# A change to a kernel

A Trainium2 kernel in raw Bass. Each change is traced through the code before it is run; then its result is given, and at the end why.

## The inputs

The reference program's inputs, by name, type and shape:

~~~text
x: float32 [4, 512, 256]
ctx_1024: float32 [4, 512, 256]
g_xattn: float32 [1]
g_ffn: float32 [1]
L0_xattn_Wq: float32 [256, 256]
L0_xattn_bq: float32 [256]
L0_xattn_Wk: float32 [256, 256]
L0_xattn_bk: float32 [256]
L0_xattn_Wv: float32 [256, 256]
L0_xattn_bv: float32 [256]
L0_xattn_Wo: float32 [256, 256]
L0_xattn_bo: float32 [256]
L0_ffn_w_router: float32 [256, 8]
L0_ffn_fc1_w: float32 [8, 256, 512]
L0_ffn_fc2_w: float32 [8, 256, 256]
L0_ffn_gate_w: float32 [256, 512]
L0_ffn_up_w: float32 [256, 512]
L0_ffn_down_w: float32 [512, 256]
~~~

## The kernel

This version passes the check below. Parts that the changes do not touch are left out, as marked.

~~~python
from contextlib import ExitStack
import concourse.bass as bass
from concourse import mybir
P = 128
ALU = mybir.AluOpType
# ... lines 6 to 12 stand in the diff
                   w_router, fc1_w, fc2_w, gate_w, up_w, down_w, out):
    B, S, D = x.shape
    H = 16
    DK = D // H
    T = B * S
    NT = T // P
    TB = S // P
    DC = D // P
    E = fc1_w.shape[0]
    I2 = fc1_w.shape[2]
    IE = I2 // 2
    ISH = gate_w.shape[1]
    IC = ISH // P
# ... lines 26 to 34 stand in the diff
    VS = DK + 1
    VROW = (H - 1) * VS + VW
    UR = 32
    UP = P // UR
# ... lines 39 to 41 left out
    SLOTS = WHOLE + MIXED
    UN = 3
    FIRST_MIXED = 2 * UN
    MIXED_AT = [FIRST_MIXED + UN * m for m in range(MIXED)]
# ... lines 46 to 53 stand in the diff
    SPARE = -(-(UP * SLOTS - 2 * T // UR) // UP)
    ROWS = E * CAP + SPARE * P
    DT = D + 2
    slot_x = nc.dram_tensor("slot_x", (ROWS, DT), F32, kind="Internal").ap()
    token_y = nc.dram_tensor("token_y", (2 * T + SLOTS * P, D), F32, kind="Internal").ap()
    with ExitStack() as stack:
        def sb(name, shape, dt=F32):
            return stack.enter_context(nc.sbuf_tensor(name, shape, dt))
        def sem(name):
            return stack.enter_context(nc.semaphore(name))
        def sems(name, n):
            return [sem(f"{name}{i}") for i in range(n)]
        ident = sb("ident", [P, P])
        before = sb("before", [P, P])
        ones = sb("ones", [P, P])
        W = {n: sb(f"w_{n}", [P, DC, D]) for n in "qkvo"}
# ... lines 70 to 73 left out
        wdown = sb("wdown", [P, IC, D])
        fc2 = sb("fc2", [P, IE // P, E, D])
        bias_qk = sb("bias_qk", [P, 2, DC])
        bias_sc = sb("bias_sc", [P, 2, DC])
        bv_col = sb("bv_col", [P, DC])
        bv_wide = sb("bv_wide", [P, DC, P])
        bo_row = sb("bo_row", [P, D])
        tg_bo = sb("tg_bo", [P, D])
        gates = sb("gates", [P, 2])
        tg = sb("tg", [P, 2])
        X = sb("X", [P, NT, D])
        CH = sb("CH", [P, NT, DT])
        ZERO = sb("ZERO", [P, DT])
        stats = sb("stats", [P, NT, 6])
        mv = sb("mv", [P, NT, 2])
# ... lines 89 to 94 stand in the diff
        R4 = sb("R4", [P, NT * VROW + 1024])
        PS = stack.enter_context(nc.psum_tensor("PS", [P, 8, 512], F32))
        fc1 = R3[:, :].rearrange("p (c e n) -> p c e n", c=DC, e=E)
# ... lines 98 to 113 stand in the diff
        SCALES = W["v"][:, :, :].rearrange("p c d -> p (c d)")
        CTX = CH[:, :, :].rearrange("p t d -> p (t d)")[:, 24:24 + TURNED // 2 * S].rearrange("p (n s) -> p n s", s=S)
        LAST = W["k"][:, :, :].rearrange("p c d -> p (c d)").rearrange("p (q w) -> p q w", q=TB)
        CTT = R4[:, 0:512]
        H2T = R1[:, 0:4096].rearrange("p (c n) -> p c n", c=DC)
        SG = R2[:, 4096:5120].rearrange("p (s n) -> p s n", s=2)
        HS = R1[:, 4096:8192].rearrange("p (s c n) -> p s c n", s=2, c=IC)
# ... lines 121 to 127 left out
        FU2 = R1[:, 4096:6144].rearrange("p (g c n) -> p g c n", g=UP, c=IE // P)
        GA = R3[:, :].rearrange("p (t k d) -> p t k d", t=NT, k=2)
# ... lines 130 to 170 left out
        w_in = {n: sem(f"w_in_{n}") for n in ("q", "k", "v", "o", "router", "shared", "fc1", "fc2", "bias", "small")}
        x_in = sems("x_in", B)
        ct_in = sems("ct_in", 2)
        const_ready, consts, units_io = sem("const_ready"), sem("consts"), sem("units_io")
        fu1_dve, fu1_act, fu2_dve, fu2_act = (sem(n) for n in ("fu1_dve", "fu1_act", "fu2_dve", "fu2_act"))
        scaled = sem("scaled")
        ln_stats, ln_mv, ln_ve, ln_rstd = sem("ln_stats"), sem("ln_mv"), sem("ln_ve"), sem("ln_rstd")
# ... lines 178 to 185 stand in the diff
        va_ones = sem("va_ones")
        ld_group = sems("ld_group", NG)
        kones = sem("kones")
        smax_done, max_ready = sem("smax_done"), sem("max_ready")
        mt_done, m1_ready, m2_ready = sem("mt_done"), sem("m1_ready"), sem("m2_ready")
        m_in = sems("m_in", 2)
        st_done, exp_done, pv_done, ot_ready = sem("st_done"), sem("exp_done"), sem("pv_done"), sem("ot_ready")
        ot_t, rden_ready, ctx_ready = sem("ot_t"), sem("rden_ready"), sem("ctx_ready")
        ctx_in, den_in, scale_out = sems("ctx_in", 2), sems("den_in", 2), sems("scale_out", 2)
        scale_ready, scale_in, ctx_scaled = sem("scale_ready"), sems("scale_in", 2), sem("ctx_scaled")
        ct_t, wo_done, x1_ready = (sem(n) for n in ("ct_t", "wo_done", "x1_ready"))
        ctt_ready, h2t_ready = sems("ctt_ready", DC), sems("h2t_ready", DC)
        wr_zero, lt_done, lt_ready = sem("wr_zero"), sem("lt_done"), sem("lt_ready")
        tg_bo_ready, x_biased = sem("tg_bo_ready"), sem("x_biased")
        h2_ready, h2_t, lg_done, lg_ready = (sem(n) for n in ("h2_ready", "h2_t", "lg_done", "lg_ready"))
        dve_route, chosen, ranked, placed = sem("dve_route"), sem("chosen"), sem("ranked"), sem("placed")
        counted, table_ready, gap_ready, exp_sc = sem("counted"), sem("table_ready"), sem("gap_ready"), sem("exp_sc")
        tokens_in, token_of, dest_ready, combined = (sem(n) for n in ("tokens_in", "token_of", "dest_ready", "combined"))
        zero_ready, zero_out, padded, scattered = sem("zero_ready"), sem("zero_out"), sem("padded"), sem("scattered")
        gu_done, silu_ready, hs_ready, down_done, base_ready = (sem(n) for n in ("gu_done", "silu_ready", "hs_ready", "down_done", "base_ready"))
        xg_in = sems("xg_in", UN)
        xg_t, xgt_ready, h1_done, se_ready, he_ready, he1 = (sem(n) for n in ("xg_t", "xgt_ready", "h1_done", "se_ready", "he_ready", "he1"))
        he_t, het_ready, y_done, y_ready = (sem(n) for n in ("he_t", "het_ready", "y_done", "y_ready"))
        y_out = sems("y_out", UN)
        ga_in = sems("ga_in", B)
        tile_ready, out_done = sem("tile_ready"), sem("out_done")
# ... lines 212 to 220 left out
            return WHOLE + MIXED_AT.index(j) if mixed(j) else WHOLE_AT.index(j)
        def units(m):
            return range(UP * m, UP * (m + 1))
# ... lines 224 to 229 stand in the diff
        OUT_AT = TB + 1
        M2_AT = 2 * TB + 1
        BE = B - 2
# ... lines 233 to 235 left out
        USERS = [("wo", 0, 0), ("wo", 0, 1), ("wo", 1, 0), ("wo", 1, 1), ("h2_t", 0, 0), ("h2_t", 0, 1), ("wo", 2, 0),
# ... lines 237 to 240 left out
        def bank(kind, b, part=0):
            return 3 + USERS.index((kind, b, part)) % 3
# ... lines 243 to 250 left out
        def qk_bank(b, j):
            return 2 + j if b < B - 1 or j < 2 else j - 2
        def smax_bank(n):
            if n < 7:
                return (7, 6)[n % 2]
            if n < 14:
                return (7, 1)[n % 2]
            return (6, 4, 5)[n % 3] if n < EARLY else 3 + n % 3
        def max_user(n):
            users = [m for m in range(n) if smax_bank(m) == smax_bank(n)]
# ... lines 261 to 269 left out
        def _(sp):
            sp.dma_start(CT[:, 0, :, :], ctxT[:, 0:S].rearrange("(c p) n -> p c n", p=P)).then_inc(ct_in[0], 16)
            sp.dma_start(W["k"][:, :, :], WkT.rearrange("(c p) n -> p c n", p=P)).then_inc(w_in["k"], 16)
            sp.dma_start(W["q"][:, :, :], WqT.rearrange("(c p) n -> p c n", p=P)).then_inc(w_in["q"], 16)
            sp.dma_start(CT[:, 1, :, :], ctxT[:, S:2 * S].rearrange("(c p) n -> p c n", p=P)).then_inc(ct_in[1], 16)
            for b in range(1, B):
                if b == 2:
                    sp.wait_ge(x_in[0], 16)
                sp.dma_start(X[:, b * TB:(b + 1) * TB, :], x[b].rearrange("(t p) d -> p t d", p=P)).then_inc(x_in[b], 16)
            sp.dma_start(bv_col[:, :], bv.rearrange("(c p) -> p c", p=P), allow_slow_non_contiguous=True)\
              .then_inc(w_in["small"], 16)
            for t_, src in ((gates[:, 0:1], g_xattn), (gates[:, 1:2], g_ffn), (bo_row[:, :], bo)):
                sp.dma_start(t_, src.partition_broadcast(P)).then_inc(w_in["small"], 16)
            sp.dma_start(W["o"][:, :, :], WoT.rearrange("(c p) n -> p c n", p=P)).then_inc(w_in["o"], 16)
# ... lines 284 to 309 stand in the diff
                sp.dma_start(DENS[:, i % 2, :], OT[i % 2][DK:P:P // G, :].rearrange("j (q n) -> j q n", n=G * TB)).then_inc(den_in[i % 2], 16)
            def store_scale(i):
                sp.wait_ge(scale_ready, i + 1)
                sp.dma_start(r_scr[i].rearrange("j (q n) -> (j q) n", n=G * TB), SCALE[:, i % 2, :]).then_inc(scale_out[i % 2], 16)
            def load_scale(i):
# ... lines 315 to 318 left out
                sp.dma_start(SCALES[64 * (i % 2):64 * (i % 2 + 1), :],
                             r_scr[i].unsqueeze(1).to_broadcast([G, DK, S])).then_inc(scale_in[i % 2], 16)
            def load_expert(e):
                e = slice(e, e + 1)
                for c in range(DC):
                    sp.dma_start(fc1[:, c, e, :], fc1_w[e, c * P:(c + 1) * P, :].rearrange("e p n -> p e n"))\
                      .then_inc(w_in["fc1"], 16)
                for c in range(IE // P):
                    sp.dma_start(fc2[:, c, e, :], fc2_w[e, c * P:(c + 1) * P, :].rearrange("e p n -> p e n"))\
                      .then_inc(w_in["fc2"], 16)
            EXPERTS_AT = {GROUPS - NG: (0,), GROUPS - 2: (1, 2)}
            store_parts(0)
            parts_stored(0)
            load_group(0)
            store_parts(1)
            load_group(1)
            store_parts(2)
            load_group(2)
            load_max(0)
            load_group(3)
            store_parts(3)
            for i in range(GROUPS):
# ... lines 341 to 351 stand in the diff
                    store_scale(i - 2)
                if 0 <= i - 3 < TURNED:
                    load_scale(i - 3)
                if i == GROUPS - NG + 1:
                    for t_, src in ((wgate, gate_w), (wup, up_w), (wdown, down_w)):
                        sp.dma_start(t_[:, :, :], src.rearrange("(c p) n -> p c n", p=P)).then_inc(w_in["shared"], 16)
                    sp.wait_ge(wr_zero, 1)
                    sp.dma_start(wr[:, :, 0:E], w_router.rearrange("(c p) n -> p c n", p=P)).then_inc(w_in["router"], 16)
# ... lines 360 to 410 left out
            for b in range(B):
                sp.dma_start(GA[:, b * TB:(b + 1) * TB, :, :].rearrange("p t k d -> p t (k d)"),
                             token_y[2 * b * S:2 * (b + 1) * S, :].rearrange("(t p k) d -> p t (k d)", p=P, k=2))\
                  .then_inc(ga_in[b], 16)
            for n in range((NT - TB) // 2):
                b, h = divmod(n, 2)
                sp.wait_ge(tile_ready, 2 * n + 2)
                sp.dma_start(out[b, 2 * h * P:2 * (h + 1) * P, :].rearrange("(t p) d -> p t d", p=P),
                             X[:, 2 * n:2 * n + 2, :]).then_inc(out_done, 16)
            for t in range(TB):
                sp.wait_ge(base_ready, 2 * (B - 1) + t + 1)
                sp.dma_start(out[B - 1, t * P:(t + 1) * P, :], X[:, NT - TB + t, :]).then_inc(out_done, 16)
            sp.wait_ge(out_done, 16 * ((NT - TB) // 2 + TB))
        @block.gpsimd
        def _(pool):
            nc.gpsimd.memset(ident[:, :], 0.0).then_inc(const_ready, 1)
            nc.gpsimd.memset(before[:, :], 1.0).then_inc(const_ready, 1)
            nc.gpsimd.memset(ones[:, :], 1.0).then_inc(consts, 1)
            nc.gpsimd.memset(minus_half[:, :], -0.5).then_inc(consts, 1)
            nc.gpsimd.memset(ZERO[:, 0:D], 0.0).then_inc(zero_ready, 1)
            nc.gpsimd.memset(ZERO[:, D:D + 1], 16.0 * T).then_inc(zero_ready, 1)
            nc.gpsimd.memset(ZERO[:, D + 1:DT], -1.0).then_inc(zero_ready, 1)
# ... lines 433 to 450 left out
            pool.wait_ge(consts, 2)
            pool.wait_ge(va_ones, 1)
            def rstd_first(b):
# ... lines 454 to 482 stand in the diff
                nc.gpsimd.tensor_tensor(rstd[:, sl], var_eps[:, sl], minus_half[:, sl], ALU.pow).then_inc(ln_rstd, 1)
                pool.wait_ge(wo_done, 2 * (b + 1))
                nc.gpsimd.iota(CH[:, sl, D], [[2 * P, TB]], base=2 * P * TB * b, channel_multiplier=2,
                               allow_small_or_imprecise_dtypes=True).then_inc(tokens_in, 1)
            def scale_context(n):
# ... lines 488 to 490 left out
                nc.gpsimd.tensor_tensor(CTX[:, n, :], CTX[:, n, :], SCALES, ALU.mult).then_inc(ctx_scaled, 1)
# ... lines 492 to 513 left out
            for t in range(NT):
                nc.gpsimd.tensor_tensor(X[:, t, :], X[:, t, :], tg_bo[:, :], ALU.add).then_inc(x_biased, 1)
            def pack_out(i):
                pool.wait_ge(ot_ready, i + 1)
                for j in range(G):
                    at = G * DK * (i % 2) + DK * j
                    pool.dma_start(CTX[at:at + DK, i // 2, :], OT[i % 2][P // G * j:P // G * j + DK, :]).then_inc(ctx_in[i % 2], 16)
# ... lines 521 to 541 left out
        def _(act):
            act.dma_start(W["v"][:, :, :], WvT.rearrange("(c p) n -> p c n", p=P)).then_inc(w_in["v"], 16)
            act.dma_start(X[:, 0:TB, :], x[0].rearrange("(t p) d -> p t d", p=P)).then_inc(x_in[0], 16)
            for t_, src in ((bias_qk[:, 0, :], bq), (bias_qk[:, 1, :], bk)):
                act.dma_start(t_, src).then_inc(w_in["bias"], 16)
            def v_copy(b, h):
                act.wait_ge(v_done, 2 * b + h + 1)
                at = slice(b * TB + 2 * h, b * TB + 2 * h + 2)
                nc.scalar.copy(VA[:, at, 0:H * VS].rearrange("p t (h w) -> p t h w", w=VS)[:, :, :, 0:DK],
                               PS[:, v_bank(b, h), :].rearrange("p (t h w) -> p t h w", t=2, w=DK)).then_inc(va_ready, 1)
# ... lines 552 to 554 left out
            act.wait_ge(w_in["bias"], 32)
            nc.scalar.activation(bias_sc[:, 0, :], bias_qk[:, 0, :], ACT.Copy, scale=0.25).then_inc(scaled, 1)
            nc.scalar.activation(bias_sc[:, 1, :], bias_qk[:, 1, :], ACT.Copy).then_inc(scaled, 1)
            act.wait_ge(scaled, 2)
            act.wait_ge(w_in["q"], 16)
            for c in range(DC):
                nc.scalar.activation(W["q"][:, c, :], W["q"][:, c, :], ACT.Copy, scale=0.25).then_inc(wq_scaled, 1)
            def xnt_copy(b):
                if b >= 2:
                    act.wait_ge(qk_done, 4 * (b - 1))
                for c in range(DC):
                    act.wait_ge(xt_done, 2 * b + c + 1)
                    nc.scalar.copy(XNT[:, b % 2, c, :], PS[:, c, :]).then_inc(xnt_ready, 1)
            def bias_of(j):
                return bias_sc[:, 1 - j // 2, j % 2:j % 2 + 1]
            def first_part(b, j):
# ... lines 571 to 586 stand in the diff
            for b in range(B):
                if b > 1:
                    for h in range(2):
                        v_copy(b, h)
                first_part(b, 0)
                first_part(b, 1)
                if b + 2 < B:
                    load_context(b + 2)
# ... lines 595 to 614 stand in the diff
                act.wait_ge(pv_done, TB * (i + 1))
                if 2 <= i < TURNED + 2:
                    act.wait_ge(ctx_in[i % 2], G * times(i - 2))
                    act.wait_ge(den_in[i % 2], times(i - 2))
                if i >= TURNED + 2:
                    act.wait_ge(ot_t, i - TURNED - 1)
                nc.scalar.copy(OT[i % 2], PS[:, 6, :]).then_inc(ot_ready, 1)
            def h2t_first(b):
                act.wait_ge(h2_t, 2 * b + 1)
                nc.scalar.copy(H2T[:, 0, b * S:(b + 1) * S], PS[:, bank("h2_t", b, 0), :]).then_inc(h2t_ready[0], 1)
            for i in range(GROUPS):
                for kt in range(TB):
                    for j in range(G):
                        act.wait_ge(st_done, G * (TB * i + kt) + j + 1)
                        if i:
                            act.wait_ge(pv_done, TB * (i - 1) + kt + 1)
                        nc.scalar.activation(PT[:, kt, j, :], PS[:, (G * (TB * i + kt) + j) % 3, :], ACT.Exp).then_inc(exp_done, 1)
                        n = TB * i + kt - TAIL
                        if j == 3 and n in (2, 4):
                            h2t_first(n // 2 - 1)
                        if j == 2 and kt == 0 and i:
                            out_copy(i - 1)
                        if j == 1 and kt == 2 and i + 1 < GROUPS:
# ... lines 638 to 658 left out
            nc.scalar.copy(XGT[:, 0, :], PS[:, 0, 0:D]).then_inc(xgt_ready, 1)
            def hidden_copy(j, u):
                act.wait_ge(he_t, j + 1)
                nc.scalar.copy(HET[:, u, :], PS[:, 4, 0:IE]).then_inc(het_ready, 1)
# ... lines 663 to 665 left out
            def unit_first(m, c):
# ... lines 667 to 671 left out
                for r, g in zip(fu_act, (2, 3)):
                    nc.scalar.copy(FU1[:, g, c:c + 1, :], fc1[:, c, unit_expert(r), :]).then_inc(fu1_act, 1)
            def unit_second(m):
                act.wait_ge(y_done, MIXED_AT[m] - UN + 1)
                for r, g in zip(fu_act, (2, 3)):
                    for c in range(IE // P):
                        nc.scalar.copy(FU2[:, g, c:c + 1, :], fc2[:, c, unit_expert(r), :]).then_inc(fu2_act, 1)
            for j in range(SLOTS):
# ... lines 680 to 683 left out
                if j + 1 < SLOTS:
                    act.wait_ge(xg_t, j + 2)
                    nc.scalar.copy(XGT[:, (u + 1) % UN, :], PS[:, 0, 0:D]).then_inc(xgt_ready, 1)
                if j:
                    hidden_copy(j - 1, (j - 1) % UN)
                m, at = divmod(j - (FIRST_MIXED - UN), UN)
                if 0 <= m < MIXED:
                    if at < DC:
                        unit_first(m, at)
# ... lines 693 to 699 left out
        def _(dve):
            def layernorm(b, n0):
                sl = slice(b * TB, (b + 1) * TB)
                for t in range(TB):
                    nc.vector.bn_stats(stats[:, b * TB + t, :], X[:, b * TB + t, :]).then_inc(ln_stats, 1)
# ... lines 705 to 708 left out
                nc.vector.tensor_scalar(var_eps[:, sl], mv[:, sl, 1], EPS, None, ALU.add).then_inc(ln_ve, 1)
            def normalise(b, n0, dst, ready):
                dve.wait_ge(ln_rstd, n0 + b + 1)
                for t in range(TB):
                    tt = b * TB + t
# ... lines 714 to 725 stand in the diff
                for _ in range(count):
                    one_max(next(early))
            def m_second(i):
                dve.wait_ge(m1_ready, i + 1)
# ... lines 730 to 741 stand in the diff
                normalise(b, 0, lambda t: XN[:, b % 2, t, :], xn_ready)
            def statistics_x(b):
                dve.wait_ge(x_in[b], 16)
# ... lines 745 to 748 left out
            dve.wait_ge(scaled, 2)
# ... lines 750 to 771 left out
            def head_max(s):
                for qt in range(TB):
                    one_max(TB * s + qt)
# ... lines 775 to 779 left out
            def denominators(i):
# ... lines 781 to 784 left out
                nc.vector.reciprocal(rden[:, i % 2, :, :], o[:, :, :, DK]).then_inc(rden_ready, 1)
            def head_out(i):
                dve.wait_ge(rden_ready, i - TURNED + 1)
                o = PS[:, 7, :].rearrange("p (q h w) -> p q h w", q=TB, h=G)
                nc.vector.tensor_tensor(
                    LAST[:, :, (i - TURNED) * G * DK:(i - TURNED + 1) * G * DK].rearrange("p q (h w) -> p q h w", h=G),
                    o[:, :, :, 0:DK], rden[:, i % 2, :, :].unsqueeze(3).to_broadcast([P, TB, G, DK]),
                    ALU.mult).then_inc(ctx_ready, 1)
            def bias_row():
                dve.wait_ge(bo_scaled, 1)
                dve.wait_ge(bvo_done, 1)
                nc.vector.scalar_tensor_tensor(out=tg_bo[:, :], in0=PS[:, 7, 0:D], scalar=tg[:, 0:1], in1=tg_bo[:, :],
                                               op0=ALU.mult, op1=ALU.add).then_inc(tg_bo_ready, 1)
# ... lines 798 to 800 left out
            def residual(b, halves=(0, 1)):
                dve.wait_ge(x_biased, TB * (b + 1))
                for h in halves:
                    dve.wait_ge(wo_done, 2 * b + h + 1)
                    tt = slice(b * TB + 2 * h, b * TB + 2 * h + 2)
                    nc.vector.scalar_tensor_tensor(out=X[:, tt, :], in0=PS[:, bank("wo", b, h), :].rearrange("p (t d) -> p t d", t=2),
                                                   scalar=tg[:, 0:1], in1=X[:, tt, :], op0=ALU.mult, op1=ALU.add)\
# ... lines 808 to 811 left out
            def h2t_second(b):
                dve.wait_ge(h2_t, 2 * b + 2)
                dve.wait_ge(st_done, G * TB * (GROUPS - 1 + b // 2))
                nc.vector.tensor_copy(H2T[:, 1, b * S:(b + 1) * S], PS[:, bank("h2_t", b, 1), :]).then_inc(h2t_ready[1], 1)
# ... lines 816 to 825 left out
            def hidden(b, c):
# ... lines 827 to 830 left out
                nc.vector.tensor_tensor(HS[:, b % 2, c, :], SG[:, n % 2, :], PS[:, gu_bank(n, 1), :], ALU.mult)\
                    .then_inc(hs_ready, 1)
            def shared_out(b, h):
                dve.wait_ge(down_done, 2 * b + h + 1)
                tt = slice(b * TB + 2 * h, b * TB + 2 * h + 2)
                nc.vector.scalar_tensor_tensor(out=X[:, tt, :], in0=PS[:, 6 + h, :].rearrange("p (t d) -> p t d", t=2),
                                               scalar=tg[:, 1:2], in1=X[:, tt, :], op0=ALU.mult, op1=ALU.add)\
                    .then_inc(base_ready, 1)
            def shared_tile(t):
                dve.wait_ge(down_done, 2 * (B - 1) + t + 1)
                nc.vector.scalar_tensor_tensor(out=X[:, NT - TB + t, :], in0=PS[:, down_bank(B - 1, t), 0:D],
                                               scalar=tg[:, 1:2], in1=X[:, NT - TB + t, :], op0=ALU.mult, op1=ALU.add)\
# ... lines 843 to 853 left out
            def choose(b):
                tiles = range(b * TB, (b + 1) * TB)
                sl = slice(b * TB, (b + 1) * TB)
# ... lines 857 to 860 left out
                step(nc.vector.tensor_copy(CH[:, sl, D + 1], ixf[:, sl, 0]))
                step(nc.vector.tensor_tensor(OH[:, sl, :, :], io8[:, :].unsqueeze(1).unsqueeze(1).to_broadcast([P, TB, 2, E]),
                                             ixf[:, sl, :].unsqueeze(3).to_broadcast([P, TB, 2, E]), ALU.is_equal))
                step(nc.vector.tensor_tensor(OHS[:, sl, :], OH[:, sl, 0, :], OH[:, sl, 1, :], ALU.add))
                for t in tiles:
                    ins = nc.vector.tensor_tensor(PRE[:, t + 1, :], PRE[:, t, :], OHS[:, t, :], ALU.add)
# ... lines 867 to 881 left out
            def tabulate():
# ... lines 883 to 886 left out
                nc.vector.tensor_tensor(pad[:, :], PS[0:1, bank("count", 0), 0:E], ecap[0:1, :], ALU.add).then_inc(table_ready, 1)
# ... lines 888 to 898 left out
                nc.vector.scalar_tensor_tensor(out=row[:, :], in0=io40[0:1, :], scalar=float(P), in1=rowf[:, 0:WHOLE],
                                               op0=ALU.mult, op1=ALU.add).then_inc(table_ready, 1)
# ... lines 901 to 905 left out
            def tabulate_units():
# ... lines 907 to 931 left out
                nc.vector.scalar_tensor_tensor(out=unit_row[:, :], in0=rowf[:, :], scalar=taken[0:1, 0:1],
                                               in1=unit_io[:, 1, :], op0=ALU.add, op1=ALU.add).then_inc(table_ready, 1)
# ... lines 934 to 958 left out
            for i in range(GROUPS):
                for kt in range(TB):
# ... lines 961 to 963 left out
                    for qt in range(TB):
# ... lines 965 to 973 left out
                        if TB * kt + qt == M2_AT and i + 1 < GROUPS:
                            m_second(i + 1)
                    tail(TB * i + kt - TAIL)
# ... lines 977 to 1001 left out
            nc.vector.tensor_tensor(sc[:, 0, :], mx8[:, :, 1], mx8[:, :, 0], ALU.subtract).then_inc(gap_ready, 1)
# ... lines 1003 to 1010 left out
            def scales():
                dve.wait_ge(exp_sc, 1)
                step(nc.vector.tensor_scalar(sc[:, 2, :], sc[:, 1, :], 1.0, None, ALU.add))
                step(nc.vector.reciprocal(sc[:, 3, :], sc[:, 2, :]))
                step(nc.vector.tensor_tensor(sc[:, 0, :], sc[:, 1, :], sc[:, 3, :], ALU.mult))
                step(nc.vector.tensor_scalar(scg[:, 0, :], sc[:, 3, :], tg[:, 1:2], None, ALU.mult))
                step(nc.vector.tensor_scalar(scg[:, 1, :], sc[:, 0, :], tg[:, 1:2], None, ALU.mult))
            def slot_result(j):
# ... lines 1019 to 1021 left out
                nc.vector.tensor_copy(YE[:, u, :], PS[:, 5 + u, 0:D]).then_inc(y_ready, 1)
            def destination(j):
                u = j % UN
                dve.wait_ge(xg_in[u], rows_in(j))
                nc.vector.scalar_tensor_tensor(out=destf[:, j:j + 1], in0=XG[:, u, D + 1:DT], scalar=eidf[:, table_column(j):table_column(j) + 1],
                                               in1=XG[:, u, D:D + 1], op0=ALU.not_equal, op1=ALU.add).then_inc(token_of, 1)
# ... lines 1028 to 1047 left out
            for j in range(SLOTS):
                it, u = divmod(j, UN)
                dve.wait_ge(se_ready, j + 1)
                wait(dve, he_t, j - UN + 1)
                nc.vector.tensor_tensor(HE[:, u, :], SE[:, u, :], PS[:, 1 + u, IE:I2], ALU.mult).then_inc(he_ready, 1)
# ... lines 1053 to 1060 left out
                m, at = divmod(j - (FIRST_MIXED - UN), UN)
                if 0 <= m < MIXED:
                    if at < DC:
                        unit_first(m, at)
# ... lines 1065 to 1068 left out
            def combine(t):
                dve.wait_ge(ga_in[t // TB], 16)
                dve.wait_ge(base_ready, 2 * min(t // TB + 1, B - 1))
                nc.vector.scalar_tensor_tensor(out=X[:, t, :], in0=GA[:, t, 0, :], scalar=scg[:, 0, t:t + 1],
                                               in1=X[:, t, :], op0=ALU.mult, op1=ALU.add).then_inc(combined, 1)
                dve.wait_ge(combined, t + 1)
                nc.vector.scalar_tensor_tensor(out=X[:, t, :], in0=GA[:, t, 1, :], scalar=scg[:, 1, t:t + 1],
                                               in1=X[:, t, :], op0=ALU.mult, op1=ALU.add).then_inc(tile_ready, 1)
            tiles = iter(range(NT))
            def combine_next(count):
                for _ in range(count):
# ... lines 1080 to 1091 left out
        def _(pe):
            mm = nc.tensor.matmul
            pe.wait_ge(consts, 1)
            for _ in range(WARM):
                mm(PS[:, 7, 0:P], ones[:, :], ones[:, :], start=True, stop=True)
            pe.wait_ge(consts, 3)
            def rows_transpose(b):
                for c in range(DC):
                    pe.wait_ge(xn_ready, TB * (b + 1))
                    if b:
                        pe.wait_ge(xnt_ready, 2 * b)
                    pe.wait_ge(va_ready, 2 * b if b == B - 1 else 1)
                    for t in range(TB):
# ... lines 1105 to 1115 stand in the diff
                    pe.wait_ge(va_ready, 5)
# ... lines 1117 to 1129 stand in the diff
                if i == 1:
                    pe.wait_ge(tg_bo_ready, 1)
                wait(pe, m2_ready, i)
                if i >= TURNED + 2:
                    pe.wait_ge(ctx_ready, i - TURNED - 1)
                nc.tensor.transpose(PS[0:G * TB, 7, 0:P], nmax[:, i % 2, :], ident[:, :]).then_inc(mt_done, 1)
            early = iter(range(EARLY))
            def early_scores(count):
                for _ in range(count):
                    scores_for_max(next(early))
            def value_rows(b, h, tiles=(0, 1)):
                pe.wait_ge(w_in["v"], 16)
# ... lines 1142 to 1148 left out
                for t in (2 * h + n for n in tiles):
                    for c in range(DC):
                        last = mm(PS[:, v_bank(b, h), (t % 2) * D:(t % 2 + 1) * D], CT[:, b % 2, c, t * P:(t + 1) * P],
                                  W["v"][:, c, :], start=(c == 0), stop=(c == DC - 1))
                    if t % 2:
                        last.then_inc(v_done, 1)
                    early_scores(EARLY_V[b][t])
            def chunk(b, j):
# ... lines 1157 to 1163 stand in the diff
                    pe.wait_ge(max_ready, 14)
                if j < 2:
                    pe.wait_ge(w_in["k"], 16)
# ... lines 1167 to 1169 left out
                for c in range(DC):
                    last = mm(PS[:, qk_bank(b, j), :], w[:, c, (j % 2) * P:(j % 2 + 1) * P], src[:, b % 2, c, :],
# ... lines 1172 to 1197 left out
            def values(i, kt):
                b, g = divmod(i, NG)
                pe.wait_ge(exp_done, G * (TB * i + kt + 1))
                if kt == 0 and i:
                    pe.wait_ge(ot_ready, i)
                if kt == 0 and i == 0:
                    pe.wait_ge(va_ready, 2 * B)
                    pe.wait_ge(max_ready, EARLY)
                for j in range(G):
                    last = mm(PS[32 * j:32 * j + VW, 6, :], VA[:, b * TB + kt, (g * G + j) * VS:(g * G + j) * VS + VW], PT[:, kt, j, :],
                              start=(kt == 0), stop=(kt == TB - 1), tile_position=(0, 32 * j))
                last.then_inc(pv_done, 1)
            def out_transpose(i):
# ... lines 1211 to 1213 left out
                for qt in range(TB):
                    last = nc.tensor.transpose(PS[:, 7, qt * P:(qt + 1) * P], OT[i % 2][:, qt * P:(qt + 1) * P], ident[:, :])
                last.then_inc(ot_t, 1)
            def bank_free(kind, b, part=0):
                n = USERS.index((kind, b, part))
# ... lines 1219 to 1221 left out
                kind, b, part = USERS[n - 3]
                if kind == "ctx_t":
                    pe.wait_ge(ctt_ready[part], 1)
                if kind == "wo":
                    pe.wait_ge(x1_ready, 2 * b + part + 1)
                if kind == "h2_t":
                    pe.wait_ge(h2t_ready[part], b + 1)
                if kind == "router":
                    pe.wait_ge(lg_ready, b + 1)
                if kind == "rank":
# ... lines 1232 to 1238 left out
            def out_projection(b, halves=(0, 1)):
                pe.wait_ge(w_in["o"], 16)
# ... lines 1241 to 1243 left out
                for h in halves:
                    bank_free("wo", b, h)
                    for t in range(2):
                        for c in range(DC):
                            last = mm(PS[:, bank("wo", b, h), t * D:(t + 1) * D],
# ... lines 1249 to 1259 left out
            def router(b):
                pe.wait_ge(w_in["router"], 16)
# ... lines 1262 to 1264 left out
                for t in range(TB):
                    for c in range(DC):
                        last = mm(PS[32 * t:32 * (t + 1), bank("router", b), 0:P], wr[:, c, :],
                                  H2T[:, c, b * S + t * P:b * S + (t + 1) * P],
# ... lines 1269 to 1273 left out
            def rank(b):
                sl = slice(b * TB, (b + 1) * TB)
                at = PS[:, bank("rank", b), 0:TB * E]
                pe.wait_ge(chosen, b + 1)
                bank_free("rank", b)
                mm(at, before[:, :], OHS[:, sl, :].rearrange("p t e -> p (t e)"), start=True, stop=False)
                mm(at, ones[:, :], PRE[:, sl, :].rearrange("p t e -> p (t e)"), start=False, stop=True).then_inc(ranked, 1)
            def bias_product():
                pe.wait_ge(bv_ready, DC)
                pe.wait_ge(w_in["o"], 16)
                pe.wait_ge(m2_ready, 1)
                for c in range(DC):
                    last = mm(PS[:, 7, 0:D], bv_wide[:, c, :], W["o"][:, c, :], start=(c == 0), stop=(c == DC - 1))
# ... lines 1287 to 1306 left out
            early_scores(2)
            pe.wait_ge(consts, 9)
            for i in range(GROUPS):
                b, g = divmod(i, NG)
                pe.wait_ge(m_in[i % 2], 32 * (i // 2 + 1))
                if i < NG:
                    pe.wait_ge(kones, g + 1)
# ... lines 1314 to 1333 stand in the diff
                        values(i, kt - 1)
                    elif i:
                        values(i - 1, TB - 1)
                    if kt == 1 and i > TURNED:
                        out_transpose(i - 1)
                    mx[2]()
                    scores(kt, 3)
                    mx[3]()
                    tail(TB * i + kt - TAIL)
            values(GROUPS - 1, TB - 1)
            def gate_or_up(b, c, k):
                n = IC * b + c
                if k == 0:
                    if n == 0:
                        pe.wait_ge(w_in["shared"], 48)
# ... lines 1349 to 1359 left out
                for d in range(DC):
                    last = mm(PS[:, gu_bank(n, k), :], w[:, d, c * P:(c + 1) * P], H2T[:, d, b * S:(b + 1) * S],
# ... lines 1362 to 1367 left out
            def down_part(b, c, t):
# ... lines 1369 to 1371 left out
                last = mm(PS[:, down_bank(b, t), half * D:(half + 1) * D], HS[:, b % 2, c, t * P:(t + 1) * P],
# ... lines 1373 to 1383 left out
            def count():
                pe.wait_ge(placed, B)
                bank_free("count", 0)
                mm(PS[:, bank("count", 0), 0:E], ones[:, :], PRE[:, NT, :], start=True, stop=True).then_inc(counted, 1)
            assert BE == 2 and IC == 4
# ... lines 1389 to 1417 left out
            pe.wait_ge(w_in["fc1"], 16 * DC * E)
            pe.wait_ge(w_in["fc2"], 16 * (IE // P) * E)
# ... lines 1420 to 1442 left out
            def first_product(j):
# ... lines 1444 to 1446 left out
                if mixed(j):
# ... lines 1448 to 1450 left out
                    for c in range(DC):
                        for g in range(UP):
                            last = mm(PS[UR * g:UR * (g + 1), 1 + u, :], XGT[:, u, c * P + UR * g:c * P + UR * (g + 1)],
                                      FU1[:, g, c, :], start=(c == 0), stop=(c == DC - 1), tile_position=(0, UR * g))
                else:
                    e = expert_of(expert1[u])
                    for c in range(DC):
                        last = mm(PS[:, 1 + u, :], XGT[:, u, c * P:(c + 1) * P], fc1[:, c, e, :],
# ... lines 1459 to 1516 left out
def kernel(**inputs):
# ... lines 1518 to 1521 left out
    B, S, D = a['x'].shape
# ... lines 1523 to 1541 left out
~~~

## The check

Each version is built for the chip and then run in the instruction-level simulator with its race detector on. The run must end, and the outputs must be finite and agree with the reference within bounds. A version can fail by a data race, a semaphore race, a deadlock, NaN or inf, wrong values, a read of memory that it has not written, or a refusal by the build. The simulator fills memory that was never written with NaN and refuses most reads of bytes that still belong to an earlier tile.

## Change 1, to the kernel above

~~~diff
--- before.py
+++ after.py
@@ -6,7 +6,7 @@
 ACT = mybir.ActivationFunctionType
 AX = mybir.AxisListType
 F32 = mybir.dt.float32
-BF16 = mybir.dt.bfloat16
+F32R = mybir.dt.float32r
 U32 = mybir.dt.uint32
 I32 = mybir.dt.int32
 def flamingo_layer(nc, x, ctxT, g_xattn, g_ffn, WqT, bq, WkT, bk, WvT, bv, WoT, bo,
@@ -26,9 +26,11 @@
     G = 4
     NG = H // G
     GROUPS = B * NG
-    TERMS = 6
-    Q_PART = [0, 1, 2, 0, 1, 0]
-    K_PART = [0, 0, 0, 1, 1, 2]
+    TERMS = 3
+    Q_PART = [0, 1, 0]
+    K_PART = [0, 0, 1]
+    UNIT = 2 * TERMS
+    HALF = P // 2
     KS = TERMS * DK
     KM = KS + 2
     VW = 2 * DK
@@ -46,8 +48,8 @@
     WHOLE_AT = [j for j in range(SLOTS) if j not in MIXED_AT]
     assert MIXED_AT[-1] + UN <= SLOTS
     EPS = 1e-5
-    q_scr = nc.dram_tensor("q_parts", (B, 3, D, S), BF16, kind="Internal").ap()
-    k_scr = nc.dram_tensor("k_parts", (B, 3, D, S), BF16, kind="Internal").ap()
+    q_scr = nc.dram_tensor("q_parts", (B, 2, D, S), F32, kind="Internal").ap()
+    k_scr = nc.dram_tensor("k_parts", (B, 2, D, S), F32, kind="Internal").ap()
     TURNED = GROUPS - 2
     r_scr = nc.dram_tensor("o_scales", (TURNED, G, S), F32, kind="Internal").ap()
     CAP = T + P
@@ -89,6 +91,8 @@
         var_eps = sb("var_eps", [P, NT])
         rstd = sb("rstd", [P, NT])
         minus_half = sb("minus_half", [P, NT])
+        with nc.sbuf_tensor("QK", [P, 8192], F32R) as QK:
+            pass
         R1 = sb("R1", [P, 8192])
         R2 = sb("R2", [P, 8192])
         R3 = sb("R3", [P, 8192])
@@ -98,16 +102,14 @@
         XN = R2[:, 0:2048].rearrange("p (s t d) -> p s t d", s=2, t=TB)
         XNT = R2[:, 2048:4096].rearrange("p (s c n) -> p s c n", s=2, c=DC)
         CT = R2[:, 4096:6144].rearrange("p (s c n) -> p s c n", s=2, c=DC)
-        REST = R3[:, 0:2048].rearrange("p (j n) -> p j n", j=4)
-        QP = R3[:, 5120:8192].bitcast(BF16).rearrange("p (j a n) -> p j a n", j=4, a=3)
-        QS = [R1[:, 1024 * g:1024 * (g + 1)].bitcast(BF16).rearrange("p (h n) -> p h n", h=G) for g in range(NG)]
-        KST = [R1[:, 4096 + 1024 * g:4096 + 1024 * (g + 1)].bitcast(BF16).rearrange("p (h n) -> p h n", h=G)
-               for g in range(NG)]
+        QP = R3[:, 4096:8192].rearrange("p (j a n) -> p j a n", j=4, a=2)
+        QS = [QK[:, 1024 * g:1024 * (g + 1)].rearrange("p (h n) -> p h n", h=2) for g in range(NG)]
+        KST = [QK[:, 4096 + 1024 * g:4096 + 1024 * (g + 1)].rearrange("p (h n) -> p h n", h=2) for g in range(NG)]
         PT = R2[:, :].rearrange("p (k h n) -> p k h n", k=TB, h=G)
         VA = R4[:, 0:NT * VROW].rearrange("p (t w) -> p t w", t=NT)
         OT = [R4[:, NT * VROW + 512 * i:NT * VROW + 512 * (i + 1)] for i in range(2)]
         nmax = sb("nmax", [P, 2, G * TB])
-        mparts = sb("mparts", [G * TB, 2, 2, P], BF16)
+        mparts = sb("mparts", [G * TB, 2, 2, P])
         rden = sb("rden", [P, 2, TB, G])
         DENS = sb("DENS", [P, 2, G * TB])
         SCALE = sb("SCALE", [P, 2, G * TB])
@@ -178,8 +180,7 @@
         xn_ready, xt_done, xnt_ready = sem("xn_ready"), sem("xt_done"), sem("xnt_ready")
         qk_done, v_done = sem("qk_done"), sem("v_done")
         wq_scaled = sem("wq_scaled")
-        q1_ready, q2_ready, q3_ready = (sem(n) for n in ("q1_ready", "q2_ready", "q3_ready"))
-        rest_ready = sem("rest_ready")
+        high_ready, low_ready = sem("high_ready"), sem("low_ready")
         qp_out = sems("qp_out", 4)
         va_ready = sem("va_ready")
         bv_ready, bvo_done, bo_scaled = sem("bv_ready"), sem("bvo_done"), sem("bo_scaled")
@@ -224,6 +225,11 @@
         EARLY = 6 * G
         EARLY_V = ((0, 0, 0, 0), (0, 0, 0, 0), (0, 0, 0, 0), (1, 1, 2, 2))
         EARLY_J = ((0, 0, 0, 0), (0, 0, 0, 0), (2, 2, 2, 2), (2, 2, 2, 2))
+        def max_tile(n):
+            i, m = divmod(n, G * TB)
+            h, m = divmod(m, 2 * TB)
+            qt, r = m // 2, 1 - m % 2
+            return i, (h, r, qt), 2 * TB * r + TB * h + qt
         def smax_schedule(i, kt):
             s = 4 * i + 6 + kt
             return s if s < GROUPS * G else None
@@ -284,26 +290,32 @@
             def store_parts(b):
                 for j in range(4):
                     dst = k_scr if j < 2 else q_scr
-                    sp.wait_ge(q3_ready, 4 * b + j + 1)
+                    sp.wait_ge(low_ready, 4 * b + j + 1)
                     sp.dma_start(dst[b, :, (j % 2) * P:(j % 2 + 1) * P, :].rearrange("a p n -> p a n"), QP[:, j, :, :])\
                       .then_inc(qp_out[j], 16)
             def parts_stored(b):
                 for j in range(4):
                     sp.wait_ge(qp_out[j], 16 * (b + 1))
-            def load_group(i, terms=range(TERMS)):
+            def load_group(i, pieces=range(UNIT)):
                 b, g = divmod(i, NG)
                 if i >= NG:
                     sp.wait_ge(st_done, G * TB * (i - NG + 1))
+                else:
+                    sp.wait_ge(kones, g + 1)
                 rows = slice(g * G * DK, (g + 1) * G * DK)
-                for t in terms:
-                    sp.dma_start(QS[g][t * DK:(t + 1) * DK, :, :],
-                                 q_scr[b, Q_PART[t], rows, :].rearrange("(h d) n -> d h n", h=G)).then_inc(ld_group[g], 16)
-                    sp.dma_start(KST[g][t * DK:(t + 1) * DK, :, :],
-                                 k_scr[b, K_PART[t], rows, :].rearrange("(h d) n -> d h n", h=G)).then_inc(ld_group[g], 16)
+                for piece in pieces:
+                    t, r = divmod(piece, 2)
+                    at = slice(HALF * r + t * DK, HALF * r + (t + 1) * DK)
+                    sp.dma_start(QS[g][at, :, :].bitcast(F32),
+                                 q_scr[b, Q_PART[t], rows, :].rearrange("(h r d) n -> r d h n", r=2, d=DK)[r])\
+                      .then_inc(ld_group[g], 16)
+                    sp.dma_start(KST[g][at, :, :].bitcast(F32),
+                                 k_scr[b, K_PART[t], rows, :].rearrange("(h r d) n -> r d h n", r=2, d=DK)[r])\
+                      .then_inc(ld_group[g], 16)
             def load_max(i):
                 for part, s in ((0, m1_ready), (1, m2_ready)):
                     sp.wait_ge(s, i + 1)
-                    sp.dma_start(QS[i % NG][KS + part:KS + part + 1, :, :].rearrange("p h n -> p (h n)"),
+                    sp.dma_start(QS[i % NG][KS + part:P:HALF, :, :].bitcast(F32).rearrange("p h n -> p (h n)"),
                                  mparts[:, i % 2, part, :]).then_inc(m_in[i % 2], 16)
             def load_sums(i):
                 sp.wait_ge(ot_ready, i + 1)
@@ -341,11 +353,11 @@
                 if i and (i + 3) % NG == 0 and i + 3 < GROUPS:
                     parts_stored((i + 3) // NG)
                 if 0 < i and i + 3 < GROUPS:
-                    load_group(i + 3, range(0, TERMS - 2))
+                    load_group(i + 3, range(0, UNIT - 2))
                 if i + 1 < GROUPS:
                     load_max(i + 1)
                 if 0 < i and i + 3 < GROUPS:
-                    load_group(i + 3, range(TERMS - 2, TERMS))
+                    load_group(i + 3, range(UNIT - 2, UNIT))
                 if 0 <= i - 1 < TURNED:
                     load_sums(i - 1)
                 if 0 <= i - 2 < TURNED:
@@ -454,29 +466,21 @@
                 pool.wait_ge(ln_ve, b + 1)
                 sl = slice(b * TB, (b + 1) * TB)
                 nc.gpsimd.tensor_tensor(rstd[:, sl], var_eps[:, sl], minus_half[:, sl], ALU.pow).then_inc(ln_rstd, 1)
-            def third_part(b, j):
-                pool.wait_ge(q2_ready, 4 * b + j + 1)
-                nc.gpsimd.tensor_tensor(QP[:, j, 2, :], REST[:, j, :], QP[:, j, 1, :], ALU.subtract).then_inc(q3_ready, 1)
             rstd_first(0)
             rstd_first(1)
-            assert NG == B
-            for b in range(B):
-                for j in range(4):
-                    if b + 2 < B and j == (1 if b else 2):
-                        rstd_first(b + 2)
-                    third_part(b, j)
-                pool.wait_ge(q3_ready, 4 * (b + 1))
-                if b == 0:
-                    pool.wait_ge(w_in["small"], 64)
-                    for c in range(DC):
-                        nc.gpsimd.tensor_scalar(bv_wide[:, c, :], ones[:, :], bv_col[:, c:c + 1], None, ALU.mult).then_inc(bv_ready, 1)
-                    pool.wait_ge(bv_ready, DC)
-                if b == B - 1:
-                    pool.wait_ge(scaled, 3)
-                    nc.gpsimd.tensor_scalar(tg_bo[:, :], bo_row[:, :], tg[:, 0:1], None, ALU.mult).then_inc(bo_scaled, 1)
-                    pool.wait_ge(bo_scaled, 1)
-                nc.gpsimd.memset(KST[b][KS:KM, :, :], 1.0).then_inc(kones, 1)
-                pool.wait_ge(kones, b + 1)
+            for g in range(NG):
+                nc.gpsimd.memset(KST[g][:, :, :].bitcast(F32), 1.0).then_inc(kones, 1)
+                if g == 1:
+                    rstd_first(2)
+            rstd_first(3)
+            pool.wait_ge(kones, NG)
+            pool.wait_ge(w_in["small"], 64)
+            for c in range(DC):
+                nc.gpsimd.tensor_scalar(bv_wide[:, c, :], ones[:, :], bv_col[:, c:c + 1], None, ALU.mult).then_inc(bv_ready, 1)
+            pool.wait_ge(bv_ready, DC)
+            pool.wait_ge(scaled, 3)
+            nc.gpsimd.tensor_scalar(tg_bo[:, :], bo_row[:, :], tg[:, 0:1], None, ALU.mult).then_inc(bo_scaled, 1)
+            pool.wait_ge(bo_scaled, 1)
             def rstd_second(b):
                 pool.wait_ge(ln_ve, B + b + 1)
                 sl = slice(b * TB, (b + 1) * TB)
@@ -571,16 +575,13 @@
                 act.wait_ge(qk_done, 4 * b + j + 1)
                 if b:
                     act.wait_ge(qp_out[j], 16 * b)
-                nc.scalar.activation(QP[:, j, 0, :], PS[:, qk_bank(b, j), :], ACT.Identity, bias=bias_of(j),
-                                     scale=1.0).then_inc(q1_ready, 1)
-            def second_part(b, j):
-                act.wait_ge(rest_ready, 4 * b + j + 1)
-                nc.scalar.copy(QP[:, j, 1, :], REST[:, j, :]).then_inc(q2_ready, 1)
+                nc.scalar.activation(QP[:, j, 0, :].bitcast(F32R), PS[:, qk_bank(b, j), :], ACT.Identity, bias=bias_of(j),
+                                     scale=1.0).then_inc(high_ready, 1)
             def m_first(i):
                 act.wait_ge(mt_done, i + 1)
                 if i >= 2:
                     act.wait_ge(m_in[i % 2], 32 * (i // 2))
-                nc.scalar.copy(mparts[:, i % 2, 0, :], PS[0:G * TB, 7, 0:P]).then_inc(m1_ready, 1)
+                nc.scalar.copy(mparts[:, i % 2, 0, :].bitcast(F32R), PS[0:G * TB, 7, 0:P]).then_inc(m1_ready, 1)
             def load_context(b):
                 act.wait_ge(v_done, 2 * (b - 1))
                 act.dma_start(CT[:, b % 2, :, :], ctxT[:, b * S:(b + 1) * S].rearrange("(c p) n -> p c n", p=P)).then_inc(ct_in[b % 2], 16)
@@ -595,20 +596,16 @@
                 if b == 0:
                     xnt_copy(0)
                     v_copy(1, 0)
-                second_part(b, 0)
                 if 0 < b < B - 1:
                     xnt_copy(b + 1)
                 if b == B - 1:
                     m_first(0)
                 first_part(b, 2)
-                second_part(b, 1)
                 first_part(b, 3)
                 if b == 0:
                     xnt_copy(1)
-                second_part(b, 2)
                 if b == 0:
                     v_copy(1, 1)
-                second_part(b, 3)
             act.wait_ge(w_in["small"], 64)
             nc.scalar.activation(tg[:, :], gates[:, :], ACT.Tanh).then_inc(scaled, 1)
             def out_copy(i):
@@ -714,12 +711,11 @@
                     nc.vector.tensor_scalar(dst(t), X[:, tt, :], mv[:, tt, 0:1], rstd[:, tt:tt + 1],
                                             ALU.subtract, ALU.mult).then_inc(ready, 1)
             def one_max(n):
-                s, qt = divmod(n, TB)
-                i, j = divmod(s, G)
+                i, _, at = max_tile(n)
                 dve.wait_ge(smax_done, n + 1)
                 if n % 16 == 0 and i >= 2:
                     dve.wait_ge(mt_done, i - 1)
-                nc.vector.tensor_reduce(nmax[:, i % 2, j * TB + qt:j * TB + qt + 1], PS[:, smax_bank(n), :], AX.X,
+                nc.vector.tensor_reduce(nmax[:, i % 2, at:at + 1], PS[:, smax_bank(n), :], AX.X,
                                         ALU.max, negate=True).then_inc(max_ready, 1)
             early = iter(range(EARLY))
             def early_max(count):
@@ -730,12 +726,10 @@
                 nc.vector.tensor_tensor(mparts[:, i % 2, 1, :], PS[0:G * TB, 7, 0:P], mparts[:, i % 2, 0, :],
                                         ALU.subtract).then_inc(m2_ready, 1)
             def rest(b, j):
-                dve.wait_ge(q1_ready, 4 * b + j + 1)
-                if b:
-                    dve.wait_ge(q3_ready, 4 * (b - 1) + j + 1)
-                nc.vector.scalar_tensor_tensor(out=REST[:, j, :], in0=PS[:, qk_bank(b, j), :],
+                dve.wait_ge(high_ready, 4 * b + j + 1)
+                nc.vector.scalar_tensor_tensor(out=QP[:, j, 1, :], in0=PS[:, qk_bank(b, j), :],
                                                scalar=bias_sc[:, 1 - j // 2, j % 2:j % 2 + 1], in1=QP[:, j, 0, :],
-                                               op0=ALU.add, op1=ALU.subtract).then_inc(rest_ready, 1)
+                                               op0=ALU.add, op1=ALU.subtract).then_inc(low_ready, 1)
             def normalise_x(b):
                 if b >= 2:
                     dve.wait_ge(xt_done, 2 * (b - 1))
@@ -1105,11 +1099,11 @@
                         last = nc.tensor.transpose(PS[:, c, t * P:(t + 1) * P], XN[:, b % 2, t, c * P:(c + 1) * P], ident[:, :])
                     last.then_inc(xt_done, 1)
             def scores_for_max(n):
-                s, qt = divmod(n, TB)
-                i, j = divmod(s, G)
+                i, (h, r, qt), _ = max_tile(n)
                 b, g = divmod(i, NG)
-                if j == 0 and qt == 0:
-                    pe.wait_ge(ld_group[g], 16 * 2 * TERMS * (b + 1))
+                if n % (G * TB) == 0:
+                    pe.wait_ge(ld_group[g], 16 * 2 * UNIT * (b + 1))
+                at = slice(HALF * r, HALF * r + KS)
                 if n == 0:
                     pe.wait_ge(va_ready, 4)
                 if n == 1:
@@ -1117,13 +1111,13 @@
                 if n == 7:
                     pe.wait_ge(xnt_ready, 2 * B)
                 if n == 14:
-                    pe.wait_ge(rest_ready, 4 * (B - 1))
+                    pe.wait_ge(low_ready, 4 * (B - 1))
                 if n == 15:
                     pe.wait_ge(va_ready, 7)
                 if n == EARLY:
-                    pe.wait_ge(rest_ready, 4 * (B - 1) + 2)
+                    pe.wait_ge(low_ready, 4 * (B - 1) + 2)
                 wait(pe, max_ready, max_user(n))
-                mm(PS[:, smax_bank(n), :], QS[g][0:KS, j, qt * P:(qt + 1) * P], KST[g][0:KS, j, :],
+                mm(PS[:, smax_bank(n), :], QS[g][at, h, qt * P:(qt + 1) * P], KST[g][at, h, :],
                    start=True, stop=True).then_inc(smax_done, 1)
             def max_transpose(i):
                 pe.wait_ge(max_ready, TB * G * (i + 1))
@@ -1157,7 +1151,7 @@
                 if j == 2:
                     pe.wait_ge(xnt_ready, 2 * (b + 1))
                 if b:
-                    pe.wait_ge(rest_ready, 4 * (b - 1) + j + 1)
+                    pe.wait_ge(low_ready, 4 * (b - 1) + j + 1)
                 if b == B - 1 and j == 2:
                     pe.wait_ge(va_ready, 2 * B)
                 if b == B - 1 and j == 3:
@@ -1314,20 +1308,22 @@
                 def scores(kt, j):
                     n = G * (TB * i + kt) + j
                     if n < 2:
-                        pe.wait_ge(rest_ready, 4 * B - 1 + n)
+                        pe.wait_ge(low_ready, 4 * B - 1 + n)
                     if n >= 3:
                         pe.wait_ge(exp_done, n - 2)
-                    mm(PS[:, n % 3, :], KST[g][0:KM, j, kt * P:(kt + 1) * P], QS[g][0:KM, j, :],
+                    h, r = divmod(j, 2)
+                    at = slice(HALF * r, HALF * r + KM)
+                    mm(PS[:, n % 3, :], KST[g][at, h, kt * P:(kt + 1) * P], QS[g][at, h, :],
                        start=True, stop=True).then_inc(st_done, 1)
                 for kt in range(TB):
                     s = smax_schedule(i, kt)
                     mx = [lambda n=TB * s + qt: scores_for_max(n) for qt in range(TB)] if s is not None else \
                         [lambda: None] * TB
                     scores(kt, 0)
+                    mx[0]()
                     scores(kt, 1)
-                    mx[0]()
+                    mx[1]()
                     scores(kt, 2)
-                    mx[1]()
                     if kt == 2 and i + 1 < GROUPS:
                         max_transpose(i + 1)
                     if kt:
~~~

### Trace

1. The hunks, in order.
 - `F32R` replaces `BF16`.
 - `TERMS` goes from 6 to 3, with `UNIT`=6 and `HALF`=64 added.
 - The DRAM scratches become two F32 parts.
 - `QK` [P, 8192] F32R is allocated and released just before `R1`. `REST` is gone, `QP` is now R3[4096:8192], `QS`/`KST` are views of `QK`, and `mparts` is F32.
 - Semaphores q1/q2/q3/rest become `high_ready`/`low_ready`.
 - `max_tile` sets a new order of max tiles.
 - SP: `load_group` loads 6 pieces with a `kones` wait, and `load_max` writes strided partitions.
 - Pool: the third part is gone, and whole-`KST` memsets come early.
 - ACT: `second_part` is gone, and two outputs are F32R.
 - DVE: `rest` writes QP part 1, and `one_max` takes a new column.
 - PE: operands start at partition 0 or 64, waits are renamed, and two `mx` calls move.

2. Does `QK` share bytes with `R1` and nothing else? `with nc.sbuf_tensor("QK", ...)` closes at once, and the next allocation is `R1` of the same 32 KiB per partition, so both should take one address. QS[g] covers columns 1024g..1024g+1023 and KST[g] 4096+1024g onward, the same extents as the old views of R1. H2T takes R1[0:4096]. Its second half for b=0 goes to 2048..2559, which is QS[2], and `st_done` >= 16*15 covers group 14. For b=2 it goes to QS[3] and waits for 256, which covers group 15. The first half lands in QS[0] and QS[1], whose last groups are 12 and 13; `h2t_first` also follows `h2_t`, which runs in the tail schedule. The extents match the old ones, so this lifetime stands.

3. Space: `mparts` adds 1 KiB per partition, while `QK` adds nothing to the peak beside R1. The growth is small.

4. QP: 4*2*512 = 4096 columns, so 4096..8191 fits. Columns 4096..5119 are new to it. `fc1` spans all of R3, so expert loads may hit them. The first expert load is at i=12. `parts_stored(3)` runs on the same SP queue at i=9, since (9+3)%4=0, and waits for all `qp_out` at 64. The stores have therefore finished reading.

5. Parts chain. ACT `first_part` for b>0 waits for `qp_out[j]` >= 16*b, then writes part 0 and increments `high_ready`. DVE `rest` waits for 4b+j+1, reads PSUM and part 0, writes part 1 and increments `low_ready`. SP stores after `low_ready` 4b+j+1. Could DVE overwrite part 1 during the old store? ACT's `qp_out` wait precedes `high_ready`, so no. The PSUM bank is read by ACT and then DVE in sequence, and PE reuses it after `low_ready` 4(b-1)+j+1.

6. Load shapes. Rows of a group are 64 = (h2 r2 d16), and `[r]` gives [16, 2, 512]. The destination is partitions 64r+16t..+15, [16, 2, 512]. For piece 5, t=2 and r=1, so partitions 96..111. There are 12 DMAs of 16, total 192 = 16*2*UNIT. The split calls cover pieces 0..3 and 4..5. The DRAM source and the SBUF side are both F32 by bitcast, so no cast occurs; the Trainium skill's DMA page makes a float32r destination a casting DMA for GpSimd only, and the bitcast avoids that.

7. Ones rows. `memset(KST[g]...)` covers all partitions before the loads. `load_group(g)` for i<4 waits `kones` g+1, so loads come after. The loads cover 0..47 and 64..111, leaving 48, 49, 112 and 113 at 1.0. Later groups leave those rows alone. PE also waits for `kones` g+1.

8. Deadlock by the new order? Pool does memsets 0 and 1, then `rstd_first(2)` waits for `ln_ve` 3, then memsets 2 and 3. SP needs `kones` 3 only at `load_group(2)`, after `store_parts(2)`, and batch 2's parts already require its layernorm. `rstd_first(3)` waits for `ln_ve` 4, whose x loads are already issued. The later `scaled` 3 wait comes after every memset, and ACT reaches its tanh without pool's remaining work. The omitted DVE schedule of statistics is unseen, but no printed wait closes a cycle.

9. Max order. n=0 gives h=0, r=1, qt=0, column 8. n=1 gives r=0, column 0. n=7 gives r=0, qt=3, column 3. n=15 gives h=1, r=0, column 7. Each column appears once in 16, as 8r+4h+qt. After the transpose, mparts rows are (r h qt). `QS[KS+part:P:HALF]` names partitions 48 and 112 (49 and 113 for part 1), each with 1024 values in (h, n): r picks the partition, and h*512+qt*128+p the column. The 2048 values match on both sides in order. `scores` takes head j as h=j//2, r=j%2, the same mapping as the loads.

10. Unwritten reads: smax reads KS=48 rows from 0 or 64, and scores reads KM=50 rows. Rows 48/49 and 112/113 of QS are gated by `m_in` >= 32 per turn. Rows 50..63 and 114..127 are never read.

11. Row tiles. Matmuls starting at 0 and 64 may overlap, and the PSUM page warns of a collision when different row tiles write one bank. Scores use banks n%3, with `exp_done` n-2 before reuse: n=3 waits for exp 1, so tile 0 was read. Smax banks wait for `max_user`. For n=24, the bank is 3 after `low_ready` 14. n=0 uses bank 7 and n=1 bank 6. A reader lies between any two writes by different row tiles.

12. Moved `mx`. At kt=2, mx[0] waits for the max three tiles back, from kt=1, and for the `ld_group` count of group i+2; `max_transpose` still follows mx[1] as before. DVE `m_second` at step 9 comes after the maxes PE needs there. `EARLY` sums to 2+6+16=24, and n=16 needs `ld_group[1]`, loaded after `store_parts(1)`. No cycle shows.

13. Slot reuse: load of group i+3 waits for `st_done` 16*i, which covers group i-1's scores. Its smax reads are earlier on PE, and matmuls complete in program order.

14. Precision: high parts are rounded through F32R outputs and low parts carry the remainder. Three products drop only low*low. The max has high plus low against ones. Wrong values look unlikely.

15. F32R legality: both matmul operands are F32R views of QK, the output is F32, M=128 and N is 512. Low parts, DMA writes and the ones memset are produced as F32, not F32R. A builder test on producers might bite here; the Trainium skill does not say that one exists, and no printed line settles it.

16. Weighing: ordering, shapes and coverage all close. The riskiest new access is PE reading `QS`/`KST` as F32R through the released `QK`; its bytes are covered by the `ld_group`, `m_in` and `kones` waits. The remaining doubt is a builder refusal over F32R producers. The forecast is a pass.

Verdict before the run: it passes the check (chance of passing: 71 in 100).

### Result

The version passed the check. It also gave the right result on a Trainium2 chip.

## Why change 1 passed

A near version failed with a data race:

~~~text
RaceCondition: Serialization hazard (Pool instruction with Q7 core 2 writing SBUF partitions 32-47 then Pool instruction with Q7 core 0 writing SBUF partitions 32-47): the earlier instruction is Pool instruction #24 and engine Pool is only synchronized with Pool instructions through #23 when the current instruction issues; two Q7 cores both reading, or both writing, the same 16 SBUF partitions at the same time can corrupt data and hang the Pool engine (seen on trn2 hardware). Make the Pool engine wait for the earlier instruction's completion before it issues the current one.
Earlier instruction:
[cut]
~~~

From that version to this one:

~~~diff
--- before.py
+++ after.py
@@ -302,5 +302,5 @@
                     sp.wait_ge(st_done, G * TB * (i - NG + 1))
                 else:
-                    sp.wait_ge(kones, 2 * (g + 1))
+                    sp.wait_ge(kones, g + 1)
                 rows = slice(g * G * DK, (g + 1) * G * DK)
                 for piece in pieces:
@@ -470,10 +470,9 @@
             rstd_first(1)
             for g in range(NG):
-                for r in range(2):
-                    nc.gpsimd.memset(KST[g][HALF * r + 32:HALF * (r + 1), :, :].bitcast(F32), 1.0).then_inc(kones, 1)
+                nc.gpsimd.memset(KST[g][:, :, :].bitcast(F32), 1.0).then_inc(kones, 1)
                 if g == 1:
                     rstd_first(2)
             rstd_first(3)
-            pool.wait_ge(kones, 2 * NG)
+            pool.wait_ge(kones, NG)
             pool.wait_ge(w_in["small"], 64)
             for c in range(DC):
@@ -1306,5 +1305,5 @@
                 pe.wait_ge(m_in[i % 2], 32 * (i // 2 + 1))
                 if i < NG:
-                    pe.wait_ge(kones, 2 * (g + 1))
+                    pe.wait_ge(kones, g + 1)
                 def scores(kt, j):
                     n = G * (TB * i + kt) + j
~~~

The easiest break was on Pool, where the memset now stands directly behind `rstd_first(1)` with no wait between them. The GPSIMD page states that consecutive Pool instructions are no barrier between Q7 cores. The message gives the deciding rule: two cores must not write the same 16 partitions in instructions that are not synchronised.

The near version wrote `KST[g][HALF * r + 32:HALF * (r + 1), :, :]`, which is partitions 32 to 63 and then 96 to 127. Cores count from the operand's start, so core 0 wrote partitions 32-47. The earlier instruction, #24, used core 2 there, which fits an operand starting at partition 0. It is likely the `tensor_tensor` of `rstd_first(1)`; the message does not name the code line. Its output `rstd` holds other bytes, so the clash is over partitions, not addresses.

This version writes `KST[g][:, :, :]` from partition 0. Core 2 therefore has partitions 32-47 in the memset as in `rstd_first`, and each core's own order suffices. The wider memset also covers rows that the loads fill, and `sp.wait_ge(kones, g + 1)` keeps those loads behind it. One increment per group matches the waits `g + 1` and `NG`.

The trace in hindsight. The outcome was right, but the trace never tested the Q7 core map, which is what the near version broke. Step 7 decided most nearly. It established that the memset "covers all partitions before the loads" and that `kones` orders them, yet it did not compare its start partition with that of the neighbouring `rstd_first`.

Step 8 rested on DVE lines that are left out, and step 2 assumed that `QK` and `R1` get one address.

The result settles the doubt of step 15: the builder accepted parts and ones written as F32 and read as F32R. It also fits the assumption of step 2, and step 8's order ends. The chip result was right as well, for this version; no chip result is shown for the near version.

To carry over. When a change adds or reshapes a Pool compute instruction, count its Q7 cores from the operand's start partition and compare them with those of the unsynchronised Pool instructions beside it, even where the bytes differ.
